# A change to a kernel

A Trainium2 kernel in Tile for eight cores. Each change is traced through the code before it is run; then its result is given, and at the end why.

## The inputs

From the reference program:

~~~python
kernel_name = 'mk_macaron_d2_jaxref_r4_cdb059'
~~~

The reference program's inputs, by name, type and shape, before any split over the cores:

~~~text
L0_attn_emb: bfloat16 [8, 512, 256]
L0_attn_W1: bfloat16 [256, 256]
L0_attn_W2: bfloat16 [256, 256]
L0_attn_W3: bfloat16 [256, 256]
L0_attn_Wo: bfloat16 [256, 256]
L0_ffn_gate_w: bfloat16 [2, 256]
L0_ffn_w1: bfloat16 [2, 256, 1024]
L0_ffn_b1: bfloat16 [2, 1024]
L0_ffn_w2: bfloat16 [2, 1024, 256]
L0_ffn_b2: bfloat16 [2, 256]
L0_ffn_sw1: bfloat16 [256, 1024]
L0_ffn_sb1: bfloat16 [1024]
L0_ffn_sw2: bfloat16 [1024, 256]
L0_ffn_sb2: bfloat16 [256]
L1_attn_Wq: bfloat16 [256, 1024]
L1_attn_Wk: bfloat16 [256, 256]
L1_attn_Wv: bfloat16 [256, 256]
L1_attn_Wo: bfloat16 [1024, 256]
L1_ffn_w_gate: bfloat16 [704, 256]
L1_ffn_w_up: bfloat16 [704, 256]
L1_ffn_w_down: bfloat16 [256, 704]
~~~

## The kernel

This version passes the check below.

~~~python
import math
import numpy as np
import ml_dtypes
import concourse.bass as bass
import concourse.tile as tile
from concourse import mybir
BF = mybir.dt.bfloat16
F32 = mybir.dt.float32
U16 = mybir.dt.uint16
U32 = mybir.dt.uint32
I32 = mybir.dt.int32
ALU = mybir.AluOpType
ACTF = mybir.ActivationFunctionType
AX = mybir.AxisListType
ALL = ("core_a", "core_b", "hbm")
def input_shard_spec():
    return {
        "L0_attn_emb": (ALL, None, None),
        "L1_ffn_w_down": (ALL, None),
    }
def _consts():
    ident = np.eye(128, dtype=np.float32)
    r0 = np.zeros((128, 128), np.float32)
    for i in range(0, 128, 2):
        r0[i + 1, i] = -1.0
        r0[i, i + 1] = 1.0
    r1 = np.zeros((128, 128), np.float32)
    for h in range(0, 128, 64):
        for i in range(32):
            r1[h + i + 32, h + i] = -1.0
            r1[h + i, h + i + 32] = 1.0
    mats = np.concatenate([ident, r0, r1], axis=1).astype(ml_dtypes.bfloat16)
    inv0 = (1.0 / 10000.0 ** (np.arange(0, 32, 2, dtype=np.float32) / np.float32(32))).astype(np.float32)
    t0 = (np.arange(64)[None, :] * 8 + np.arange(8)[:, None]).astype(np.float32)
    f0 = np.repeat(inv0, 2)[:, None, None] * t0[None]
    f0 = np.tile(f0.reshape(32, 512), (4, 1)).astype(np.float32)
    inv1 = (1.0 / 10000.0 ** (np.arange(0, 64, 2, dtype=np.float32) / np.float32(64))).astype(np.float32)
    f1 = np.concatenate([inv1, inv1])[:, None] * np.arange(512, dtype=np.float32)[None]
    f1 = np.tile(f1, (2, 1)).astype(np.float32)
    tabs = np.concatenate([np.cos(f0), np.sin(f0), np.cos(f1), np.sin(f1)], axis=1).astype(ml_dtypes.bfloat16)
    return mats, tabs
class K:
    pass
def kernel(tc: tile.TileContext, ins: dict, outs: list) -> None:
    nc = tc.nc
    from contextlib import ExitStack
    with ExitStack() as ctx:
        _build(ctx, tc, nc, ins, outs)
def _build(ctx, tc, nc, ins, outs):
    P = 128
    out = outs[0]
    cst = ctx.enter_context(tc.tile_pool(name="cst", bufs=1))
    wk = ctx.enter_context(tc.tile_pool(name="wk", bufs=2))
    sm = ctx.enter_context(tc.tile_pool(name="sm", bufs=4))
    ps = ctx.enter_context(tc.psum_pool(name="ps", bufs=1))
    def big():
        return ps.tile([P, 2, 512], F32, name="big", tag="big", bufs=2)
    def acc():
        return ps.tile([P, 512], F32, name="acc", tag="acc", bufs=4)
    def trp(cols):
        return ps.tile([P, cols], BF, name="trp", tag="acc", bufs=4)
    mats_np, tabs_np = _consts()
    mats_d = nc.inline_tensor(mats_np, name="c_mats")
    tabs_d = nc.inline_tensor(tabs_np, name="c_tabs")
    pid = nc.sync.partition_id()
    xb16 = cst.tile([P, 4, 256], BF, name="xb16")
    xv = ins["L0_attn_emb"][0, :, :].rearrange("(t p) e -> p t e", p=P)
    nc.sync.dma_start(xb16[:, 0:2, :], xv[:, 0:2, :])
    gw = cst.tile([P, 2, 256], BF, name="gw")
    nc.scalar.dma_start(gw[:], ins["L0_ffn_gate_w"][:, :].partition_broadcast(P))
    mats = cst.tile([P, 384], BF, name="mats")
    nc.scalar.dma_start(mats[:], mats_d[:, :])
    ident = mats[:, 0:128]
    nc.sync.dma_start(xb16[:, 2:4, :], xv[:, 2:4, :])
    bias_r = cst.tile([24, 128], BF, name="bias_r")
    nc.scalar.dma_start(bias_r[0:16, :], ins["L0_ffn_b1"][:, :].rearrange("e (j p) -> (e j) p", p=P))
    nc.scalar.dma_start(bias_r[16:24, :], ins["L0_ffn_sb1"][:].rearrange("(j p) -> j p", p=P))
    b2r = cst.tile([3, 256], BF, name="b2r")
    nc.scalar.dma_start(b2r[0:2, :], ins["L0_ffn_b2"][:, :])
    nc.scalar.dma_start(b2r[2:3, :], ins["L0_ffn_sb2"][:].rearrange("(o n) -> o n", o=1))
    w1 = []
    w2 = []
    for e in range(3):
        a = cst.tile([P, 2, 1024], BF, name=f"w1_{e}")
        b = cst.tile([P, 8, 256], BF, name=f"w2_{e}")
        src1 = ins["L0_ffn_sw1"][:, :] if e == 2 else ins["L0_ffn_w1"][e, :, :]
        src2 = ins["L0_ffn_sw2"][:, :] if e == 2 else ins["L0_ffn_w2"][e, :, :]
        w1.append((a, src1))
        w2.append((b, src2))
    for e in (2, 0, 1):
        nc.sync.dma_start(w1[e][0][:], w1[e][1].rearrange("(k p) n -> p k n", p=P))
        nc.sync.dma_start(w2[e][0][:], w2[e][1].rearrange("(j p) n -> p j n", p=P))
    w1 = [a for a, _ in w1]
    w2 = [a for a, _ in w2]
    gu_raw = cst.tile([88, 2, 256], BF, name="gu_raw")
    for i, nm in enumerate(("L1_ffn_w_gate", "L1_ffn_w_up")):
        v = ins[nm][:, :].rearrange("(b j) k -> j b k", j=16)
        for jj in range(2):
            nc.sync.dma_start(
                gu_raw[jj * 44 : (jj + 1) * 44, i, :], v[bass.ds(pid * 2 + jj, 1), :, :].rearrange("o b k -> (o b) k")
            )
    dn_raw = cst.tile([32, 704], BF, name="dn_raw")
    nc.sync.dma_start(dn_raw[:], ins["L1_ffn_w_down"][:, :])
    tabs = cst.tile([P, 4, 512], BF, name="tabs")
    nc.sync.dma_start(tabs[:], tabs_d[:, :].rearrange("p (a f) -> p a f", a=4))
    wa_raw = cst.tile([P, 4, 2, 256], BF, name="wa_raw")
    for i, nm in enumerate(("L0_attn_W1", "L0_attn_W2", "L0_attn_W3", "L0_attn_Wo")):
        nc.sync.dma_start(wa_raw[:, i, :, :], ins[nm][:, :].rearrange("(m p) e -> p m e", p=P))
    wq_raw = cst.tile([P, 2, 1024], BF, name="wq_raw")
    nc.sync.dma_start(wq_raw[:], ins["L1_attn_Wq"][:, :].rearrange("(k p) n -> p k n", p=P))
    wkv = cst.tile([P, 2, 2, 256], BF, name="wkv")
    nc.sync.dma_start(wkv[:, :, 0, :], ins["L1_attn_Wk"][:, :].rearrange("(k p) n -> p k n", p=P))
    nc.sync.dma_start(wkv[:, :, 1, :], ins["L1_attn_Wv"][:, :].rearrange("(k p) n -> p k n", p=P))
    wo1 = cst.tile([P, 8, 256], BF, name="wo1")
    nc.sync.dma_start(wo1[:], ins["L1_attn_Wo"][:, :].rearrange("(c p) n -> p c n", p=P))
    X = [cst.tile([P, 256], F32, name=f"X{t}") for t in range(4)]
    mhalf = cst.tile([P, 2], F32, name="mhalf")
    nc.gpsimd.memset(mhalf[:], -0.5)
    ones = cst.tile([P, 128], BF, name="ones")
    nc.vector.memset(ones[:], 1.0)
    gd = cst.tile([P, 256], F32, name="gd")
    nc.vector.tensor_sub(gd[:], gw[:, 1, :], gw[:, 0, :])
    bt = trp(32)
    nc.tensor.transpose(bt[:, 0:24], bias_r[:], ident[0:24, 0:24])
    bias = cst.tile([P, 24], F32, name="bias")
    nc.vector.tensor_copy(bias[:], bt[:, 0:24])
    wq = cst.tile([P, 2, 1024], BF, name="wq")
    wo_pm = cst.tile([P, 2, 256], BF, name="wo_pm")
    def ln_stats(src):
        st = sm.tile([P, 6], F32, name="st")
        nc.vector.bn_stats(st[:], src)
        mv = sm.tile([P, 2], F32, name="mv")
        nc.vector.bn_aggr(mv[:], st[:])
        ve = sm.tile([P, 1], F32, name="ve")
        nc.gpsimd.tensor_scalar(ve[:], mv[:, 1:2], 1e-5, None, ALU.add)
        rs = sm.tile([P, 1], F32, name="rs")
        nc.gpsimd.tensor_tensor(rs[:], ve[:], mhalf[:, 0:1], ALU.pow)
        return mv, rs
    def normed(src, dst, mv, rs):
        nc.vector.tensor_scalar(dst, src, mv[:, 0:1], rs[:], ALU.subtract, ALU.mult)
    flip = [0]
    def evac(dst, src):
        flip[0] ^= 1
        if flip[0]:
            nc.vector.tensor_copy(dst, src)
        else:
            nc.scalar.copy(dst, src)
    den = cst.tile([P, 96], F32, name="den")
    flags = cst.tile([P, 8, 2], BF, name="flags")
    def guard_send():
        lo = sm.tile([P, 96], F32, name="lo", bufs=1)
        nc.vector.tensor_scalar(lo[:], den[:], 1e-30, None, ALU.is_gt)
        ok = sm.tile([P, 96], BF, name="okb", bufs=1)
        nc.vector.scalar_tensor_tensor(ok[:], den[:], 1e30, lo[:], ALU.is_lt, ALU.mult)
        okm = sm.tile([P, 1], F32, name="okm", bufs=1)
        nc.vector.tensor_reduce(okm[:], ok[:], axis=AX.X, op=ALU.min)
        bad = sm.tile([P, 2], BF, name="bad", bufs=1)
        nc.vector.tensor_scalar(bad[:], okm[:].to_broadcast([P, 2]), -1.0, 1.0, ALU.mult, ALU.add)
        a = acc()
        nc.tensor.matmul(a[:, 0:2], lhsT=ones[:], rhs=bad[:], start=True, stop=True)
        fl = sm.tile([P, 2], BF, name="fl", bufs=1)
        nc.vector.tensor_copy(fl[:], a[:, 0:2])
        with tc.collective(replica_groups=[list(range(8))], shared_outs=[flags[:]], sems=1) as cc:
            (recv,) = cc.sems
            inc = cc.remote_dma_broadcast_einops(flags[:], fl[:], remote_sem=recv, repeat="R p f -> S p R f")
            cc.wait_inc(recv, inc, acquire=[flags[:]])
    def guard_value():
        m = sm.tile([1, 1], I32, name="anybad", bufs=1)
        nc.vector.tensor_reduce(m[:], flags[0:1, :, :], axis=AX.XY, op=ALU.max)
        return nc.values_load(m[0:1, 0:1], min_val=0, max_val=128)
    def true_max_exp(dst, lhsT, rhs, scale):
        sp = big()
        nc.tensor.matmul(sp[:, 0, :], lhsT=lhsT, rhs=rhs, start=True, stop=True)
        mx = sm.tile([P, 1], F32, name="mx")
        nc.vector.tensor_reduce(mx[:], sp[:, 0, :], axis=AX.X, op=ALU.max)
        nm = sm.tile([P, 1], F32, name="nm")
        nc.vector.tensor_scalar(nm[:], mx[:], -scale, None, ALU.mult)
        e = wk.tile([P, 512], BF, name="esafe", tag="A")
        nc.scalar.activation(e[:], sp[:, 0, :], ACTF.Exp, bias=nm[:], scale=scale)
        tp = trp(512)
        for kt in range(4):
            nc.tensor.transpose(tp[:, kt * 128 : (kt + 1) * 128], e[:, kt * 128 : (kt + 1) * 128], ident)
        nc.scalar.copy(dst, tp[:].rearrange("p (k q) -> p k q", k=4))
    def ffn0_prep(hf, hold, first):
        xT = wk.tile([P, 3, 2, 256], BF, name="xT")
        hold.append(xT)
        src = [xb16[:, 2 * hf + q, :] if first else X[2 * hf + q][:] for q in range(2)]
        lns = [ln_stats(src[q]) for q in range(2)]
        yield 1.5
        for q in range(2):
            mv, rs = lns[q]
            xn = wk.tile([P, 3, 256], BF, name="xn3")
            junk = wk.tile([P, 256], F32, name="junk", bufs=1)
            g = sm.tile([P, 1], F32, name="g")
            nc.vector.scalar_tensor_tensor(
                junk[:], src[q], mv[:, 0:1], gd[:], ALU.subtract, ALU.mult, accum_out=g[:]
            )
            m1 = sm.tile([P, 1], F32, name="m1")
            nc.vector.tensor_scalar(m1[:], g[:], 0.0, None, ALU.is_gt)
            normed(src[q], xn[:, 2, :], mv, rs)
            nc.vector.tensor_scalar(xn[:, 1, :], xn[:, 2, :], m1[:], None, ALU.mult)
            nc.vector.tensor_sub(xn[:, 0, :], xn[:, 2, :], xn[:, 1, :])
            yield 1.0
            tp = trp(768)
            for e in (2, 1, 0):
                for k in range(2):
                    nc.tensor.transpose(
                        tp[:, (e * 2 + k) * 128 : (e * 2 + k + 1) * 128], xn[:, e, k * 128 : (k + 1) * 128], ident
                    )
            tv = tp[:].rearrange("p (e k t) -> p e k t", e=3, k=2)
            nc.scalar.copy(xT[:, 2, :, q * 128 : (q + 1) * 128], tv[:, 2, :, :])
            nc.vector.tensor_copy(xT[:, 0:2, :, q * 128 : (q + 1) * 128], tv[:, 0:2, :, :])
            yield 0.5
    def ffn0_main(hf, hold, first, dve):
        xT = hold[0]
        ac = acc()
        nc.tensor.matmul(
            ac[:],
            lhsT=ones[0:3, :],
            rhs=b2r[:, :].unsqueeze(1).to_broadcast([3, 2, 256]),
            start=True,
            stop=False,
        )
        todo = []
        def second(item):
            n, e, j, hT = item
            for q in range(2):
                nc.tensor.matmul(
                    ac[:, q * 256 : (q + 1) * 256],
                    lhsT=hT[:, q * 128 : (q + 1) * 128],
                    rhs=w2[e][:, j, :],
                    start=False,
                    stop=(n == 23 and q == 1),
                )
        n = 0
        for e in (2, 0, 1):
            for jp in range(4):
                hp = big()
                for ji in range(2):
                    j = jp * 2 + ji
                    for k in range(2):
                        nc.tensor.matmul(
                            hp[:, ji, 0:256],
                            lhsT=w1[e][:, k, j * 128 : (j + 1) * 128],
                            rhs=xT[:, e, k, :],
                            start=(k == 0),
                            stop=(k == 1),
                        )
                    hT = wk.tile([P, 256], BF, name="hT", bufs=6)
                    bc = bias[:, e * 8 + j : e * 8 + j + 1]
                    if n % dve != dve - 1:
                        nc.scalar.activation(hT[:], hp[:, ji, 0:256], ACTF.Relu, bias=bc)
                    else:
                        nc.vector.tensor_scalar(hT[:], hp[:, ji, 0:256], bc, 0.0, ALU.add, ALU.max)
                    todo.append((n, e, j, hT))
                    n += 1
                    if len(todo) > 3:
                        second(todo.pop(0))
                    yield 0.53
        while todo:
            second(todo.pop(0))
        yield 0.5
        for q in range(2):
            t = 2 * hf + q
            src = xb16[:, t, :] if first else X[t][:]
            nc.vector.scalar_tensor_tensor(X[t][:], ac[:, q * 256 : (q + 1) * 256], 0.5, src, ALU.mult, ALU.add)
        yield 0.8
    waT = cst.tile([P, 3, 2, 256], BF, name="waT")
    woT = cst.tile([P, 2, 256], BF, name="woT")
    def attn0_weights():
        for m in range(2):
            nc.gpsimd.tensor_copy(
                wo_pm[:, m, :].rearrange("p (q s) -> p q s", q=8),
                wa_raw[:, 3, m, :].rearrange("p (s q) -> p q s", q=8),
            )
        for k in range(2):
            for cp in range(2):
                nc.gpsimd.tensor_copy(
                    wq[:, k, cp * 512 : (cp + 1) * 512].rearrange("p (g e d) -> p g e d", g=4, e=2),
                    wq_raw[:, k, cp * 512 : (cp + 1) * 512].rearrange("p (e g d) -> p g e d", e=2, g=4),
                )
        for i in range(3):
            tp = trp(512)
            for m in range(2):
                for k in range(2):
                    nc.tensor.transpose(
                        tp[:, k * 256 + m * 128 : k * 256 + (m + 1) * 128],
                        wa_raw[:, i, m, k * 128 : (k + 1) * 128],
                        ident,
                    )
            evac(waT[:, i, :, :], tp[:].rearrange("p (k n) -> p k n", k=2))
            yield 2.0
        tp = trp(512)
        for m in range(2):
            for kc in range(2):
                nc.tensor.transpose(
                    tp[:, kc * 256 + m * 128 : kc * 256 + (m + 1) * 128],
                    wo_pm[:, m, kc * 128 : (kc + 1) * 128],
                    ident,
                )
        evac(woT[:], tp[:].rearrange("p (k n) -> p k n", k=2))
        yield 0.5
    o0 = cst.tile([P, 4, 256], BF, name="o0")
    def attn0(hh, safe=False):
        xT = wk.tile([P, 2, 256], BF, name="xTa")
        lns = [ln_stats(X[2 * hh + q][:]) for q in range(2)]
        yield 1.5
        for q in range(2):
            mv, rs = lns[q]
            xn = wk.tile([P, 256], BF, name="xn1")
            normed(X[2 * hh + q][:], xn[:], mv, rs)
            tp = trp(256)
            for k in range(2):
                nc.tensor.transpose(tp[:, k * 128 : (k + 1) * 128], xn[:, k * 128 : (k + 1) * 128], ident)
            nc.vector.tensor_copy(xT[:, :, q * 128 : (q + 1) * 128], tp[:].rearrange("p (k t) -> p k t", k=2))
            yield 0.6
        qk = big()
        qkb = wk.tile([P, 2, 512], BF, name="qkb", tag="qkb", bufs=1)
        for w in range(2):
            for pb in range(8):
                for g in range(4):
                    for k in range(2):
                        nc.tensor.matmul(
                            qk[32 * g : 32 * g + 32, w, pb * 64 : (pb + 1) * 64],
                            lhsT=waT[:, w, k, pb * 32 : (pb + 1) * 32],
                            rhs=xT[:, k, g * 64 : (g + 1) * 64],
                            start=(k == 0),
                            stop=(k == 1),
                            tile_position=(0, 32 * g),
                        )
                yield 0.1
            nc.scalar.copy(qkb[:, w, :], qk[:, w, :])
        A = wk.tile([P, 2, 512], BF, name="A0", tag="A")
        B = wk.tile([P, 2, 512], BF, name="B0", tag="B")
        for w in range(2):
            nc.vector.tensor_mul(A[:, w, :], qkb[:, w, :], tabs[:, 0, :])
            nc.vector.tensor_mul(B[:, w, :], qkb[:, w, :], tabs[:, 1, :])
        vp = acc()
        for g in range(4):
            for o in range(2):
                for k in range(2):
                    nc.tensor.matmul(
                        vp[64 * o : 64 * o + 64, g * 128 : (g + 1) * 128],
                        lhsT=xT[:, k, g * 64 : (g + 1) * 64],
                        rhs=waT[:, 2, k, :].rearrange("p (kt o d) -> p o kt d", o=2, d=32)[:, o, :, :],
                        start=(k == 0),
                        stop=(k == 1),
                    )
        yield 1.5
        rp = big()
        for w in range(2):
            nc.tensor.matmul(rp[:, w, :], lhsT=ident, rhs=A[:, w, :], start=True, stop=False)
            nc.tensor.matmul(rp[:, w, :], lhsT=mats[:, 128:256], rhs=B[:, w, :], start=False, stop=True)
        qkT = wk.tile([P, 2, 512], BF, name="qkT0", bufs=2)
        nc.scalar.copy(
            qkT[:, 0, :].rearrange("p (u b s) -> p b u s", u=2, b=8), rp[:, 0, :].rearrange("p (b u s) -> p b u s", b=8, u=2)
        )
        nc.vector.tensor_copy(qkT[:, 1, :], rp[:, 1, :])
        v0 = wk.tile([P, 4, 4, 33], BF, name="v0")
        nc.gpsimd.memset(v0[:], 1.0)
        nc.vector.tensor_copy(v0[:, :, :, 0:32], vp[:].rearrange("p (g kt d) -> p g kt d", g=4, kt=4))
        yield 1.0
        def av(pr, ex, gi):
            for c in range(4):
                for kt in range(4):
                    nc.tensor.matmul(
                        av_ps[pr][:, (c * 2 + gi) * 33 : (c * 2 + gi + 1) * 33],
                        lhsT=ex[:, kt, gi, c * 128 : (c + 1) * 128],
                        rhs=v0[:, 2 * pr + gi, kt, :],
                        start=(kt == 0),
                        stop=(kt == 3),
                    )
            if gi:
                a = av_ps[pr][:, 0:264].rearrange("p (c g d) -> p c g d", c=4, g=2)
                o = (hh * 2 + pr) * 8
                rd = den[:, o : o + 8].rearrange("p (c g d) -> p c g d", c=4, d=1)
                nc.vector.reciprocal(rd, a[:, :, :, 32:33])
                e0 = hh * 128 + pr * 64
                nc.vector.tensor_mul(
                    o0[:, :, e0 : e0 + 64].rearrange("p c (g d) -> p c g d", g=2),
                    a[:, :, :, 0:32],
                    rd.to_broadcast([P, 4, 2, 32]),
                )
        av_ps = {}
        prev = None
        for pr in range(2):
            ex = wk.tile([P, 4, 2, 512], BF, name="ex", tag="ex")
            if safe:
                for gi in range(2):
                    g = 2 * pr + gi
                    for c in range(4):
                        true_max_exp(
                            ex[:, :, gi, c * 128 : (c + 1) * 128],
                            qkT[32 * g : 32 * g + 32, 0, c * 128 : (c + 1) * 128],
                            qkT[32 * g : 32 * g + 32, 1, :],
                            1.0 / math.sqrt(8.0),
                        )
            for kt in range(4):
                if not safe:
                    sp = big()
                    for gi in range(2):
                        g = 2 * pr + gi
                        nc.tensor.matmul(
                            sp[:, gi, :],
                            lhsT=qkT[32 * g : 32 * g + 32, 1, kt * 128 : (kt + 1) * 128],
                            rhs=qkT[32 * g : 32 * g + 32, 0, :],
                            start=True,
                            stop=True,
                        )
                    nc.scalar.activation(ex[:, kt, :, :], sp[:], ACTF.Exp, scale=1.0 / math.sqrt(8.0))
                    yield 0.9
                if prev is not None and kt in (1, 3):
                    if kt == 1:
                        av_ps[prev[0]] = acc()
                    av(prev[0], prev[1], kt // 2)
            prev = (pr, ex)
        av_ps[1] = acc()
        av(1, prev[1], 0)
        av(1, prev[1], 1)
        yield 1.0
    def attn0_out(u):
        for st in range(2):
            t = u * 2 + st
            f = acc()
            for kc in range(2):
                nc.tensor.matmul(
                    f[:, 0:256],
                    lhsT=woT[:, kc, st * 128 : (st + 1) * 128],
                    rhs=o0[:, u * 2 + kc, :],
                    start=(kc == 0),
                    stop=(kc == 1),
                )
            nc.vector.tensor_add(X[t][:], X[t][:], f[:, 0:256])
        yield 1.0
    def quant_w(dst, src, rows, nb):
        n = nb * 16
        am = sm.tile([P, 44], F32, name="am_w", bufs=2)
        nc.vector.tensor_reduce(am[0:rows, 0:nb], src, axis=AX.X, op=ALU.max, apply_absolute_value=True)
        sc = sm.tile([P, 44], F32, name="sc_w", bufs=2)
        nc.vector.tensor_scalar(sc[0:rows, 0:nb], am[0:rows, 0:nb], 1.0 / 6.0, 1e-12, ALU.mult, ALU.max)
        iv = sm.tile([P, 44], F32, name="iv_w", bufs=2)
        nc.vector.reciprocal(iv[0:rows, 0:nb], sc[0:rows, 0:nb])
        nc.vector.tensor_scalar(iv[0:rows, 0:nb], iv[0:rows, 0:nb], 1.0 - 2.0**-22, None, ALU.mult)
        v = wk.tile([P, 704], F32, name="v_w", bufs=1)
        C = wk.tile([P, 704], F32, name="C_w", bufs=1)
        vv = v[0:rows, 0:n].rearrange("p (b j) -> p b j", j=16)
        cv = C[0:rows, 0:n].rearrange("p (b j) -> p b j", j=16)
        nc.vector.tensor_mul(vv, src, iv[0:rows, 0:nb].unsqueeze(2).to_broadcast([rows, nb, 16]))
        nc.vector.tensor_scalar(
            C[0:rows, 0:n].bitcast(U32), v[0:rows, 0:n].bitcast(U32), 0x7F800000, 0x00400000, ALU.bitwise_and, ALU.bitwise_or
        )
        nc.vector.tensor_scalar(C[0:rows, 0:n], C[0:rows, 0:n], 2.0**22, 1.5 * 2.0**22, ALU.mult, ALU.max)
        nc.vector.tensor_add(v[0:rows, 0:n], v[0:rows, 0:n], C[0:rows, 0:n])
        nc.vector.tensor_sub(v[0:rows, 0:n], v[0:rows, 0:n], C[0:rows, 0:n])
        nc.vector.tensor_mul(dst, vv, sc[0:rows, 0:nb].unsqueeze(2).to_broadcast([rows, nb, 16]))
        yield 3.0
    def quant_a(dst, src, nb):
        n = nb * 16
        am = sm.tile([P, 44], F32, name="am")
        nc.vector.tensor_reduce(
            am[:, 0:nb], src.rearrange("p j b -> p b j"), axis=AX.X, op=ALU.max, apply_absolute_value=True
        )
        w = n / 1600
        yield 2 * w
        sc = sm.tile([P, 44], F32, name="sc")
        nc.vector.tensor_scalar(sc[:, 0:nb], am[:, 0:nb], 1.0 / 6.0, 1e-12, ALU.mult, ALU.max)
        i16 = sm.tile([P, 44], BF, name="i16")
        with nc.allow_low_precision("bf16 reciprocal of the block scale"):
            nc.vector.reciprocal(i16[:, 0:nb], sc[:, 0:nb])
        s16 = sm.tile([P, 44], BF, name="s16")
        nc.gpsimd.tensor_copy(s16[:, 0:nb], sc[:, 0:nb])
        yield 0.5
        v = wk.tile([P, 704], BF, name="v_a")
        C = wk.tile([P, 704], BF, name="C_a")
        r = wk.tile([P, 704], BF, name="r_a")
        def jb(x):
            return x[:, 0:n].rearrange("p (j b) -> p j b", j=16)
        def bc(x):
            return x[:, 0:nb].unsqueeze(1).to_broadcast([P, 16, nb])
        nc.vector.tensor_mul(jb(v), src, bc(i16))
        yield 0.13 + w
        nc.vector.tensor_scalar(C[:, 0:n].bitcast(U16), v[:, 0:n].bitcast(U16), 0x7F80, 0x0040, ALU.bitwise_and, ALU.bitwise_or)
        yield 0.13 + w / 2
        nc.vector.tensor_scalar(C[:, 0:n], C[:, 0:n], 64.0, 96.0, ALU.mult, ALU.max)
        yield 0.13 + w / 2
        nc.vector.tensor_add(r[:, 0:n], v[:, 0:n], C[:, 0:n])
        yield 0.13 + w
        nc.vector.tensor_sub(r[:, 0:n], r[:, 0:n], C[:, 0:n])
        yield 0.13 + w
        nc.vector.tensor_mul(dst, jb(r), bc(s16))
        yield 0.2 + w
    NG = 544
    mine = cst.tile([P, NG], BF, name="mine")
    G = cst.tile([P, 8, NG], BF, name="G")
    def fp4_weights():
        nc.gpsimd.memset(mine[:], 0.0)
        guq = cst.tile([88, 2, 256], BF, name="guq")
        for i in range(2):
            yield from quant_w(
                guq[:, i, :].rearrange("p (j b) -> p b j", j=16),
                gu_raw[:, i, :].rearrange("p (b j) -> p b j", j=16),
                88,
                16,
            )
        dnq = cst.tile([32, 704], BF, name="dnq")
        yield from quant_w(
            dnq[:, :].rearrange("p (j b) -> p b j", j=16),
            dn_raw[:, :].rearrange("p (b j) -> p b j", j=16),
            32,
            44,
        )
        tp = trp(544)
        for i in range(2):
            for k in range(2):
                o = i * 176 + k * 88
                nc.tensor.transpose(tp[:, o : o + 88], guq[:, i, k * 128 : (k + 1) * 128], ident[0:88, 0:88])
        for c in range(6):
            w = 128 if c < 5 else 64
            o = 352 + c * 32
            nc.tensor.transpose(tp[0:w, o : o + 32], dnq[:, c * 128 : c * 128 + w], ident[0:32, 0:32])
        nc.vector.tensor_copy(mine[:, 0:512], tp[:, 0:512])
        nc.vector.tensor_copy(mine[0:64, 512:544], tp[0:64, 512:544])
        with tc.collective(replica_groups=[list(range(8))], shared_outs=[G[:]], sems=1) as cc:
            (recv,) = cc.sems
            inc = cc.remote_dma_broadcast_einops(G[:], mine[:], remote_sem=recv, repeat="R p f -> S p R f")
            cc.wait_inc(recv, inc, acquire=[G[:]])
        yield 1.0
    def ffn1(t, dst):
        mv, rs = ln_stats(X[t][:])
        yield 1.5
        xn = wk.tile([P, 256], BF, name="xn4", tag="xn1")
        nc.vector.tensor_scalar(
            xn[:].rearrange("p (j b) -> p b j", j=16),
            X[t][:].rearrange("p (b j) -> p b j", j=16),
            mv[:, 0:1],
            rs[:],
            ALU.subtract,
            ALU.mult,
        )
        yield 0.4
        xq = wk.tile([P, 256], BF, name="xq")
        yield from quant_a(xq[:].rearrange("p (j b) -> p j b", j=16), xn[:].rearrange("p (j b) -> p j b", j=16), 16)
        tp = trp(256)
        for k in range(2):
            nc.tensor.transpose(tp[:, k * 128 : (k + 1) * 128], xq[:, k * 128 : (k + 1) * 128], ident)
        xqT = wk.tile([P, 2, 128], BF, name="xqT")
        nc.scalar.copy(xqT[:], tp[:].rearrange("p (k t) -> p k t", k=2))
        yield 0.9
        h = wk.tile([P, 2, 352], BF, name="h1")
        def gate_up(hv, i):
            a = acc()
            for k in range(2):
                nc.tensor.matmul(
                    a[:, 0:352],
                    lhsT=xqT[:, k, :],
                    rhs=G[:, hv * 4 : hv * 4 + 4, i * 176 + k * 88 : i * 176 + (k + 1) * 88],
                    start=(k == 0),
                    stop=(k == 1),
                )
            return a
        for hv in range(2):
            ga = gate_up(hv, 0)
            ua = gate_up(hv, 1)
            yield 0.5
            th = wk.tile([P, 352], BF, name="th")
            nc.scalar.activation(th[:], ga[:, 0:352], ACTF.Tanh, scale=0.5)
            yield 0.6
            s = wk.tile([P, 352], BF, name="sg")
            nc.vector.scalar_tensor_tensor(s[:], th[:], 1.0, ga[:, 0:352], ALU.add, ALU.mult)
            yield 0.5
            nc.vector.tensor_mul(h[:, hv, :], s[:], ua[:, 0:352])
            yield 0.2
        yield 0.4
        hq = wk.tile([P, 704], BF, name="hq")
        yield from quant_a(hq[:].rearrange("p (j b) -> p j b", j=16), h[:].rearrange("p a (j b) -> p (a j) b", j=8), 44)
        tp = trp(768)
        for c in range(6):
            w = 128 if c < 5 else 64
            nc.tensor.transpose(tp[0:w, c * 128 : (c + 1) * 128], hq[:, c * 128 : c * 128 + w], ident)
        hT = wk.tile([P, 6, 128], BF, name="hqT")
        nc.scalar.copy(hT[:, 0:5, :], tp[:, 0:640].rearrange("p (c t) -> p c t", c=5))
        nc.vector.tensor_copy(hT[0:64, 5, :], tp[0:64, 640:768])
        yield 1.2
        a = acc()
        for c in range(6):
            w = 128 if c < 5 else 64
            nc.tensor.matmul(
                a[:, 0:256],
                lhsT=hT[0:w, c, :],
                rhs=G[0:w, :, 352 + c * 32 : 352 + (c + 1) * 32],
                start=(c == 0),
                stop=(c == 5),
            )
        yield 0.9
        nc.vector.scalar_tensor_tensor(dst, a[:, 0:256], 0.25, X[t][:], ALU.mult, ALU.add)
        yield 0.5
    xT1 = cst.tile([P, 2, 512], BF, name="xT1")
    qT = cst.tile([P, 8, 512], BF, name="qT")
    kT = cst.tile([P, 2, 512], BF, name="kT")
    v1 = cst.tile([P, 4, 4, 65], BF, name="v1")
    def attn1_pre(hf):
        if hf == 0:
            nc.gpsimd.memset(v1[:], 1.0)
        ts = slice(hf * 256, hf * 256 + 256)
        lns = [ln_stats(X[2 * hf + q][:]) for q in range(2)]
        yield 1.5
        for q in range(2):
            t = 2 * hf + q
            mv, rs = lns[q]
            xn = wk.tile([P, 256], BF, name="xn1")
            normed(X[t][:], xn[:], mv, rs)
            tp = trp(256)
            for k in range(2):
                nc.tensor.transpose(tp[:, k * 128 : (k + 1) * 128], xn[:, k * 128 : (k + 1) * 128], ident)
            nc.vector.tensor_copy(xT1[:, :, t * 128 : (t + 1) * 128], tp[:].rearrange("p (k t) -> p k t", k=2))
            yield 0.8
        todo = []
        def second(item):
            i, A, B = item
            rp = acc()
            nc.tensor.matmul(rp[:], lhsT=ident, rhs=A[:], start=True, stop=False)
            nc.tensor.matmul(rp[:], lhsT=mats[:, 256:384], rhs=B[:], start=False, stop=True)
            dst = kT[:, :, ts] if i == 0 else qT[:, 2 * (i - 1) : 2 * i, ts]
            if i % 2:
                nc.vector.tensor_copy(dst, rp[:].rearrange("p (m t) -> p m t", m=2))
            else:
                nc.scalar.copy(dst, rp[:].rearrange("p (m t) -> p m t", m=2))
        for i in range(5):
            qp = acc()
            for m in range(2):
                for k in range(2):
                    if i == 0:
                        lt = wkv[:, k, 0, m * 128 : (m + 1) * 128]
                    else:
                        mm = (i - 1) * 2 + m
                        lt = wq[:, k, mm * 128 : (mm + 1) * 128]
                    nc.tensor.matmul(
                        qp[:, m * 256 : (m + 1) * 256], lhsT=lt, rhs=xT1[:, k, ts], start=(k == 0), stop=(k == 1)
                    )
            qb = wk.tile([P, 2, 256], BF, name="qb", tag="qb")
            nc.scalar.copy(qb[:], qp[:].rearrange("p (m t) -> p m t", m=2))
            A = wk.tile([P, 2, 256], BF, name="A1", tag="A")
            B = wk.tile([P, 2, 256], BF, name="B1", tag="B")
            nc.vector.tensor_mul(A[:], qb[:], tabs[:, 2, ts].unsqueeze(1).to_broadcast([P, 2, 256]))
            nc.vector.tensor_mul(B[:], qb[:], tabs[:, 3, ts].unsqueeze(1).to_broadcast([P, 2, 256]))
            todo.append((i, A, B))
            if len(todo) > 1:
                second(todo.pop(0))
            yield 1.1
            if i == 0:
                for q in range(2):
                    t = 2 * hf + q
                    vp = acc()
                    for k in range(2):
                        nc.tensor.matmul(
                            vp[:, 0:256],
                            lhsT=xT1[:, k, t * 128 : (t + 1) * 128],
                            rhs=wkv[:, k, 1, :],
                            start=(k == 0),
                            stop=(k == 1),
                        )
                    nc.vector.tensor_copy(v1[:, t, :, 0:64], vp[:, 0:256].rearrange("p (c d) -> p c d", c=4))
                yield 0.5
        while todo:
            second(todo.pop(0))
        yield 0.5
    def attn1(qts, ready, safe=False):
        o = {}
        def av(unit, e):
            qt, cp, ex = unit
            if cp == 0 and e == 0:
                o[qt] = wk.tile([P, 1024], BF, name="o1")
            c = 2 * cp + e
            ac = acc()
            for g in range(4):
                for kt in range(4):
                    nc.tensor.matmul(
                        ac[:, g * 65 : (g + 1) * 65],
                        lhsT=ex[:, kt, e, g * 128 : (g + 1) * 128],
                        rhs=v1[:, kt, c, :],
                        start=(kt == 0),
                        stop=(kt == 3),
                    )
            a = ac[:, 0:260].rearrange("p (g d) -> p g d", g=4)
            s0 = 32 + qt * 16 + c * 4
            rd = den[:, s0 : s0 + 4].unsqueeze(2)
            nc.vector.reciprocal(rd, a[:, :, 64:65])
            nc.vector.tensor_mul(
                o[qt][:, c * 256 : (c + 1) * 256].rearrange("p (g d) -> p g d", g=4),
                a[:, :, 0:64],
                rd.to_broadcast([P, 4, 64]),
            )
        def finish(qt):
            tp = trp(1024)
            for c in range(8):
                nc.tensor.transpose(tp[:, c * 128 : (c + 1) * 128], o[qt][:, c * 128 : (c + 1) * 128], ident)
            oT = wk.tile([P, 8, 128], BF, name="oT", bufs=1)
            nc.vector.tensor_copy(oT[:], tp[:].rearrange("p (c t) -> p c t", c=8))
            yield 0.9
            f = acc()
            for c in range(8):
                nc.tensor.matmul(f[:, 0:256], lhsT=oT[:, c, :], rhs=wo1[:, c, :], start=(c == 0), stop=(c == 7))
            nc.vector.tensor_add(X[qt][:], X[qt][:], f[:, 0:256])
            ready.add(("attn1", qt))
        prev = None
        for qt in qts:
            for cp in range(2):
                ex = wk.tile([P, 4, 2, 512], BF, name="ex1", tag="ex")
                if safe:
                    for e in range(2):
                        for g in range(4):
                            true_max_exp(
                                ex[:, :, e, g * 128 : (g + 1) * 128],
                                qT[64 * e : 64 * e + 64, cp * 4 + g, qt * 128 : (qt + 1) * 128],
                                kT[64 * e : 64 * e + 64, cp, :],
                                0.125,
                            )
                for kt in range(4):
                    if not safe:
                        sp = big()
                        for e in range(2):
                            nc.tensor.matmul(
                                sp[:, e, :],
                                lhsT=kT[64 * e : 64 * e + 64, cp, kt * 128 : (kt + 1) * 128],
                                rhs=qT[64 * e : 64 * e + 64, cp * 4 : cp * 4 + 4, qt * 128 : (qt + 1) * 128],
                                start=True,
                                stop=True,
                            )
                        nc.scalar.activation(ex[:, kt, :, :], sp[:], ACTF.Exp, scale=0.125)
                        yield 0.9
                    if prev is not None and kt in (1, 2):
                        av(prev, kt - 1)
                        yield 0.3
                if prev is not None and prev[1] == 1:
                    yield from finish(prev[0])
                prev = (qt, cp, ex)
        av(prev, 0)
        av(prev, 1)
        yield 0.8
        yield from finish(prev[0])
        yield 0.5
    done = set()
    def run(*gens):
        live = [[0.0, i, g] for i, g in enumerate(gens)]
        while live:
            it = min(live, key=lambda x: (x[0], x[1]))
            try:
                it[0] += next(it[2])
            except StopIteration:
                live.remove(it)
    def task(name, gen, *after):
        while not all(a in done for a in after):
            yield 0.2
        yield from gen
        done.add(name)
    def send(t):
        every = cst.tile([P, 8, 256], BF, name="every", tag="every", bufs=2)
        with tc.collective(replica_groups=[list(range(8))], shared_outs=[every[:]], sems=1) as cc:
            (recv,) = cc.sems
            inc = cc.remote_dma_broadcast_einops(every[:], Y[t][:], remote_sem=recv, repeat="R p f -> S p R f")
            cc.wait_inc(recv, inc, acquire=[every[:]])
        nc.sync.dma_start(out[:, t * 128 : (t + 1) * 128, :].rearrange("r p f -> p r f"), every[:])
        yield 0.5
    Y = [cst.tile([P, 256], BF, name=f"Y{t}") for t in range(4)]
    def lazy(f, *a):
        yield from f(*a)
    def once(f):
        f()
        yield 0.5
    def network():
        hold = [[], [], [], []]
        run(
            task("p0", ffn0_prep(0, hold[0], True)),
            task("p1", ffn0_prep(1, hold[1], True), "p0"),
            task("f0", ffn0_main(0, hold[0], True, 4), "p0"),
            task("f1", ffn0_main(1, hold[1], True, 2), "f0", "p1"),
            task("wa", attn0_weights(), "p1"),
            task("wf", fp4_weights(), "wa"),
            task("a0", attn0(0), "f0", "wa"),
            task("a1", attn0(1), "f1", "wa"),
            task("u0", attn0_out(0), "a0", "a1"),
            task("u1", attn0_out(1), "u0"),
            task("q0", ffn0_prep(0, hold[2], False), "u0"),
            task("q1", ffn0_prep(1, hold[3], False), "u1", "q0"),
            task("g0", ffn0_main(0, hold[2], False, 4), "q0"),
            task("g1", ffn0_main(1, hold[3], False, 8), "g0", "q1"),
            task("h0", ffn1(0, X[0][:]), "g0"),
            task("h1", ffn1(1, X[1][:]), "g0"),
            task("h2", ffn1(2, X[2][:]), "g1"),
            task("h3", ffn1(3, X[3][:]), "g1"),
            task("k0", attn1_pre(0), "h0", "h1"),
            task("k1", attn1_pre(1), "h2", "h3"),
            task("at", attn1(range(4), done), "k0", "k1"),
            task("y0", ffn1(0, Y[0][:]), ("attn1", 0)),
            task("s0", send(0), "y0"),
            task("y1", ffn1(1, Y[1][:]), ("attn1", 1)),
            task("s1", send(1), "y1"),
            task("y2", ffn1(2, Y[2][:]), ("attn1", 2)),
            task("s2", send(2), "y2"),
            task("y3", ffn1(3, Y[3][:]), ("attn1", 3)),
            task("gs", once(guard_send), "s2"),
            task("s3", send(3), "y3", "gs"),
        )
    network()
    anybad = guard_value()
    with tc.If(anybad != 0):
        hold = [[], [], [], []]
        chain = []
        for i in range(2):
            chain += [ffn0_prep(i, hold[i], True), lazy(ffn0_main, i, hold[i], True, 2)]
        chain += [attn0(0, True), attn0(1, True), attn0_out(0), attn0_out(1)]
        for i in range(2):
            chain += [ffn0_prep(i, hold[2 + i], False), lazy(ffn0_main, i, hold[2 + i], False, 2)]
        chain += [ffn1(t, X[t][:]) for t in range(4)]
        chain += [attn1_pre(0), attn1_pre(1)]
        for t in range(4):
            chain += [attn1([t], set(), True), ffn1(t, Y[t][:]), send(t)]
        for g in chain:
            run(g)
~~~

## The check

Each version is built for the chip and then run in the instruction-level simulator with its race detector on. The run must end, and the outputs must be finite and agree with the reference within bounds. A version can fail by a data race, a semaphore race, a deadlock, NaN or inf, wrong values, a read of memory that it has not written, or a refusal by the build. The simulator fills memory that was never written with NaN and refuses most reads of bytes that still belong to an earlier tile. Tile gives a tile its slot at its first write; tiles of one tag take their slots in the order in which the code first writes them, while other ready work may be reordered; a deadlock over slots is found when the kernel is built.

## Change 1, to the kernel above

~~~diff
--- before.py
+++ after.py
@@ -801,7 +801,8 @@
             task("gs", once(guard_send), "s2"),
             task("s3", send(3), "y3", "gs"),
         )
-    network()
+    with tc.manual_schedule():
+        network()
     anybad = guard_value()
     with tc.If(anybad != 0):
         hold = [[], [], [], []]
~~~

### Trace

1. The diff has one hunk. `network()` becomes `with tc.manual_schedule(): network()`. No tile, shape, index, semaphore or DMA changes. What it touches is the order in which everything traced inside `network()` is issued. `guard_value()` and the `tc.If` block stay outside.

2. Meaning of the new context: its body is not printed. The name indicates that the traced order becomes the schedule, in place of the priority heap that lets ready work pass an instruction waiting for a slot. Steps 3 to 8 take that reading, with dependencies still tracked.

3. Is any value changed? Operands and the data edges between instructions are the same, so frozen order alone alters no number. For this reading, wrong values and NaN have no source in the diff.

4. Does PSUM space change? `big` is 2 x 4 KiB = 8 KiB per partition and `acc` 4 x 2 KiB = 8 KiB; together 16 KiB, exactly the eight banks. Unchanged, but `acc` has four slots and no spare bank.

5. Can the traced order need more than four `acc` tiles at once? `run` picks the generator with the least time, ties by index. First, the early phase: `f0` holds one `ac` from its bias matmul to its last `scalar_tensor_tensor`. `attn0_weights` uses each `tp` and evacuates it before the yield. `a0` beside `f1` holds `vp` or one or two `av_ps`, plus f1's `ac`: at most three, and the fourth slot serves transposes. That part closes.

6. Next, the `g1`, `h0`, `h1` phase. `h0` and `h1` both wait on "g0" with `yield 0.2`, starting at 0.0 with adjacent indices, so their times are always equal and they run in lockstep. `g1` waits on "g0" and "q1"; `q1` takes about 4.5 units against about 13 for `g0`, so `g1` starts with them. Its first instruction writes `ac = acc()`, which is held through 24 yields of 0.53, about 12.7 units, until the final read.
`h0` reaches `gate_up` after 1.5 + 0.4 + about 2.5 (`quant_a` with n = 256) + 0.9, about 5.3 units: the middle of `g1`.

7. At that time, call it T, the trace runs by hand as follows. g1's `ac`: slot 1. h0: `ga = gate_up(hv, 0)` slot 2, `ua = gate_up(hv, 1)` slot 3, then `yield 0.5`. h1 is next by tie-break: `ga` slot 4, `ua` needs a fifth. Has any of the four had its last read in the trace? g1's `ac` is read 7 units later. h0's `ga` is read last by `nc.vector.scalar_tensor_tensor(s[:], th[:], 1.0, ga[:, 0:352], ...)` at T + 1.1, and `ua` by `tensor_mul` at T + 1.6. h1's `ga` is read last at T + 1.1 too, right after h0's. So no slot is free, and every release lies after the asking matmul in the traced order.

8. Could separate engine queues rescue it, with TensorE waiting while ScalarE and VectorE run ahead? h0's `sg` on VectorE needs h0's `Tanh`, traced at T + 0.5 on ScalarE. g1 steps every 0.53, mostly with `nc.scalar.activation(hT[:], hp[:, ji, 0:256], ACTF.Relu, bias=bc)`, so a step very likely lies between. That Relu needs matmuls traced after h1's `ua` matmul. The skill's PSUM page has the ScalarE queue as strict FIFO and MATMULs in program order. The cycle then is: `ua` matmul, slot, `sg`, `Tanh`, earlier Relu, g1 matmul, `ua` matmul. Separate queues very likely do not break it, and an allocator walking the trace is stuck regardless.

9. Why did the version before pass? The heap may leave the blocked fifth tile and run h0's `Tanh`, `sg` and `tensor_mul`, freeing a slot. That freedom is what the hunk takes away.

10. Remaining places: `big` pairs are written and read within one step in `ffn0_main` and scores; `qk` in `attn0` spans yields of 0.1 with one of two slots, and the other still serves. The collectives keep their `cc.wait_inc` lines.

11. Weighing: the five live `acc` tiles follow from the printed yields. The slot deadlock, found when the kernel is built, is the forecast; the doubt is the unseen meaning of `manual_schedule`.

Verdict before the run: it deadlocks (chance of passing: 23 in 100).

### Result

The version deadlocked.

~~~text
concourse.bass_interp.DeadlockException: Deadlock detected!
Tile acc_1727 (needed by I-1728, InstMatmult from kernel.py::553) is waiting for a slot of tag 'acc' (without tag= or offset=, a tile's tag is its name) of pool 'ps' (bufs=4); all of that tag's slots are held by acc_1589, acc_1717, acc_1720, acc_1724.
If the tiles on a line above must be live at the same time, raise bufs= for their tag or give some of them another tag.
Core 0, ins I-1729, InstMatmult from kernel.py::553 deadlocked waiting for instruction I-1728, InstMatmult from kernel.py::553 to start in instruction I-1729
Core 0, ins I-1731, InstMatmult from kernel.py::242 deadlocked waiting for instruction I-1729, InstMatmult from kernel.py::553 to start in instruction I-1731
Core 0, ins I-1732, InstMatmult from kernel.py::242 deadlocked waiting for instruction I-1731, InstMatmult from kernel.py::242 to start in instruction I-1732
Core 0, ins I-1734, InstActivation from kernel.py::252 deadlocked waiting for instruction I-1732, InstMatmult from kernel.py::242 to complete in instruction I-1734
Core 0, ins I-1735, InstMatmult from kernel.py::228 deadlocked waiting for instruction I-1732, InstMatmult from kernel.py::242 to start in instruction I-1735
Core 0, ins I-1736, InstMatmult from kernel.py::228 deadlocked waiting for instruction I-1735, InstMatmult from kernel.py::228 to start in instruction I-1736
Core 0, ins I-1738, InstActivation from kernel.py::566 deadlocked waiting for instruction I-1734, InstActivation from kernel.py::252 to start in instruction I-1738
Core 0, ins I-1740, InstActivation from kernel.py::566 deadlocked waiting for instruction I-1738, InstActivation from kernel.py::566 to start in instruction I-1740
Core 0, ins I-1741, InstMatmult from kernel.py::242 deadlocked waiting for instruction I-1734, InstActivation from kernel.py::252 to complete in instruction I-1741
Core 0, ins I-1741, InstMatmult from kernel.py::242 deadlocked waiting for instruction I-1736, InstMatmu
~~~

## Trying a fix

Steps 6 and 7 found it: `acc_1727`, needed by I-1728, is h1's `ua`; `acc_1589` is g1's `ac`, `acc_1717` and `acc_1720` are h0's pair, `acc_1724` is h1's `ga`. Tracing `ua` after `sg`, the last reader of `ga`, leaves each `ffn1` one such tile.

~~~diff
--- before.py
+++ after.py
@@ -561,5 +561,4 @@
         for hv in range(2):
             ga = gate_up(hv, 0)
-            ua = gate_up(hv, 1)
             yield 0.5
             th = wk.tile([P, 352], BF, name="th")
@@ -568,4 +567,5 @@
             s = wk.tile([P, 352], BF, name="sg")
             nc.vector.scalar_tensor_tensor(s[:], th[:], 1.0, ga[:, 0:352], ALU.add, ALU.mult)
+            ua = gate_up(hv, 1)
             yield 0.5
             nc.vector.tensor_mul(h[:, hv, :], s[:], ua[:, 0:352])
~~~

With g1, h0 and h1 the count is three `acc` tiles. Later h2 and h3 hold two and k0 needs one, where the old order would have asked for five. The y tasks beside `at` also fit. No value, yield or PSUM size changes. The remaining risk is a two-slot tag such as `xn1` or `v_a`, whose overlaps by the yields stay at two, or an unseen effect of the manual order. Chance of passing: 84 in 100.

The patched version passed the check.

The run confirms that the patched order closes for the whole network and passes the check; the version was not run on a chip. The patch cures the fault: `ua` is first written after the last read of `ga`, so each `ffn1` keeps one of the two alive. It gives up the place of the second `gate_up` before the Tanh in the traced order. `manual_schedule()` stays, and the run shows no other place to mend.

## Why change 1 failed

The deciding rule comes from the message: tiles of one tag that must be live together need as many slots in `bufs`. Here the release that h1's `ua` waits for cannot come: h0's Tanh, which `sg` needs, stands on ScalarE behind g1's Relu, and that Relu needs a matmul that stands on TensorE behind h1's `ua`. Before the change the same `gate_up` lines passed, likely because ready work could pass the blocked matmul and retire h0's tiles first; those orders are not printed.

On a chip. The build stops while the instructions are being ordered, so no program exists and nothing reaches a chip.

The trace in hindsight. The forecast was right. Step 7 decided it by counting five live `acc` tiles; step 8's Relu-before-Tanh cycle is in the message.

Step 5, "one or two `av_ps`": one at a time, since `av(prev[0], prev[1], kt // 2)` at kt 3 finishes pair 0 before `av_ps[1] = acc()`.

Step 6, "about 13 units for `g0`": 12.72 + 0.5 + 0.8 = 14.02. "about 12.7 units, until the final read": 13.22.

Step 7, "read 7 units later": 13.22 − 5.27 = 7.95.

Step 10, "written and read within one step in `ffn0_main`": `hp` spans the `yield 0.53` between its two `ji`, so with `qk` both `big` slots are held.

Steps 2 and 9 rested on unseen scheduler behaviour. The deadlock bears out step 2's frozen order and step 8's "very likely"; step 9 stays likely.

To carry over. When a change fixes the schedule to the traced order, count the tiles of each tag that interleaved generators keep live across yields against `bufs`. Where they exceed it, follow each queue to see whether the release depends on an instruction that is queued behind the request.
